# Rescheduling the gate sums in the attention step: product buffers exchanged, and query-gate work moved on Pool, Vector and Scalar

A Trainium2 kernel in raw Bass, reviewed for correctness before it was run.

## The reference

~~~python
import numpy as np
import jax
import jax.numpy as jnp
def _softmax(x, axis=-1):
    return jax.nn.softmax(x, axis=axis)
def _gelu(x):
    return jax.nn.gelu(x, approximate=True)
def _silu(x):
    return jax.nn.silu(x)
def _sigmoid(x):
    return jax.nn.sigmoid(x)
def _layernorm(x, axis=-1, eps=1e-05):
    m = jnp.mean(x, axis=axis, keepdims=True)
    v = jnp.var(x, axis=axis, keepdims=True)
    return (x - m) / jnp.sqrt(v + eps)
def _scatter_add(tgt, idx, src, axis=0):
    return tgt.at[idx].add(src)
def _segment_sum(src, seg, n):
    return jax.ops.segment_sum(src, seg, n)
kernel_name = 'mk_perceiver_d1_seqx_r2_fb670f'
def setup_inputs(seed: int=0):
    np.random.seed(seed)
    _w = jnp.asarray
    def _rec_inputs():
        import jax
        import jax.numpy as jnp
        _rk = jax.random.key(seed)
        x = 7.22e-05 + 1 * jax.random.normal(jax.random.fold_in(_rk, 1), (8, 64, 512), jnp.float32)
        _lenS = 64 - jax.random.randint(jax.random.fold_in(_rk, 7), (8,), 0, max(1, 64 // 4) + 1, jnp.int32)
        _lenS2 = 1601 - jax.random.randint(jax.random.fold_in(_rk, 8), (8,), 0, max(1, 1601 // 4) + 1, jnp.int32)
        _ctx_1024P = jax.random.normal(jax.random.fold_in(_rk, 11), (8, 16, 512), jnp.float32)
        _ctx_1024c = jax.random.dirichlet(jax.random.fold_in(_rk, 511), 0.3 * jnp.ones((16,), jnp.float32), (8, 1601))
        _ctx_1024t = jnp.einsum('bsk,bkd->bsd', _ctx_1024c, _ctx_1024P)
        _ctx_1024t = _ctx_1024t * jax.lax.rsqrt(jnp.mean(jnp.square(_ctx_1024t)) + 1e-12) * 0.953939
        ctx_1024 = 4.13588e-05 + 0.999923 * (_ctx_1024t + 0.3 * jax.random.normal(jax.random.fold_in(_rk, 611), (8, 1601, 512), jnp.float32))
        return (x, ctx_1024)
    x, ctx_1024 = _rec_inputs()
    def _L0_xattn_setup():
        import jax, jax.numpy as jnp
        import numpy as np
        B, S, D_IN, D_MODEL = (4, 1024, 512, 512)
        key = jax.random.key(seed)
        ks = jax.random.split(key, 9)
        return {'q': jax.random.normal(ks[0], (B, S, D_IN), jnp.float32), 'k': jax.random.normal(ks[1], (B, S, D_IN), jnp.float32), 'v': jax.random.normal(ks[2], (B, S, D_IN), jnp.float32), 'Wq': jax.random.normal(ks[3], (D_IN, D_MODEL), jnp.float32) * 0.02, 'bq': jax.random.normal(ks[4], (D_MODEL,), jnp.float32) * 0.02, 'Wk': jax.random.normal(ks[5], (D_IN, D_MODEL), jnp.float32) * 0.02, 'bk': jax.random.normal(ks[6], (D_MODEL,), jnp.float32) * 0.02, 'Wv': jax.random.normal(ks[7], (D_IN, D_MODEL), jnp.float32) * 0.02, 'bv': jax.random.normal(ks[8], (D_MODEL,), jnp.float32) * 0.02}
    _L0_xattn_all = _L0_xattn_setup()
    _L0_xattn_in = {k: v for k, v in _L0_xattn_all.items() if k in ('Wq', 'bq', 'Wk', 'bk', 'Wv', 'bv')}
    del _L0_xattn_all
    def _L0_attn_setup():
        import jax, jax.numpy as jnp
        import numpy as np
        DIM = 512
        HEADS = 16
        HEAD_DIM = DIM // HEADS
        THRESH = 0.29514
        SHARP = 15.0
        LN_EPS = 1e-05
        NORM_EPS = 1e-12
        def _l2norm(t):
            n = jnp.sqrt(jnp.sum(t * t, axis=-1, keepdims=True))
            return t / jnp.maximum(n, NORM_EPS)
        key = jax.random.key(seed)
        ks = jax.random.split(key, 8)
        s = 1.0 / np.sqrt(DIM)
        sg = 1.0 / np.sqrt(HEAD_DIM)
        return {'x': jax.random.normal(ks[0], (2, 1024, DIM), dtype=jnp.float32), 'Wq': jax.random.uniform(ks[1], (DIM, DIM), jnp.float32, -s, s), 'Wk': jax.random.uniform(ks[2], (DIM, DIM), jnp.float32, -s, s), 'Wv': jax.random.uniform(ks[3], (DIM, DIM), jnp.float32, -s, s), 'gq': jax.random.uniform(ks[4], (HEAD_DIM,), jnp.float32, -sg, sg), 'gk': jax.random.uniform(ks[5], (HEAD_DIM,), jnp.float32, -sg, sg), 'Wo': jax.random.uniform(ks[6], (DIM, DIM), jnp.float32, -s, s), 'bo': jax.random.uniform(ks[7], (DIM,), jnp.float32, -s, s), 'ln_w': jnp.ones((DIM,), jnp.float32), 'ln_b': jnp.zeros((DIM,), jnp.float32)}
    _L0_attn_all = _L0_attn_setup()
    _L0_attn_in = {k: v for k, v in _L0_attn_all.items() if k in ('Wq', 'Wk', 'Wv', 'gq', 'gk', 'Wo', 'bo', 'ln_w', 'ln_b')}
    del _L0_attn_all
    def _L0_ffn_setup():
        import jax, jax.numpy as jnp
        import numpy as np
        B, S, H, I, E = (2, 2048, 512, 256, 8)
        key = jax.random.key(seed)
        ks = jax.random.split(key, 5)
        scale_h = 1.0 / np.sqrt(H)
        scale_i = 1.0 / np.sqrt(I)
        return {'hidden_states': jax.random.normal(ks[0], (B, S, H), dtype=jnp.float32), 'gate_w': jax.random.normal(ks[1], (E, H), dtype=jnp.float32) * scale_h, 'w_gate': jax.random.normal(ks[2], (E, I, H), dtype=jnp.float32) * scale_h, 'w_up': jax.random.normal(ks[3], (E, I, H), dtype=jnp.float32) * scale_h, 'w_down': jax.random.normal(ks[4], (E, H, I), dtype=jnp.float32) * scale_i}
    _L0_ffn_all = _L0_ffn_setup()
    _L0_ffn_in = {k: v for k, v in _L0_ffn_all.items() if k in ('gate_w', 'w_gate', 'w_up', 'w_down')}
    del _L0_ffn_all
    return {'x': x, 'ctx_1024': ctx_1024, 'L0_xattn_Wq': _L0_xattn_in['Wq'], 'L0_xattn_bq': _L0_xattn_in['bq'], 'L0_xattn_Wk': _L0_xattn_in['Wk'], 'L0_xattn_bk': _L0_xattn_in['bk'], 'L0_xattn_Wv': _L0_xattn_in['Wv'], 'L0_xattn_bv': _L0_xattn_in['bv'], 'L0_attn_Wq': _L0_attn_in['Wq'], 'L0_attn_Wk': _L0_attn_in['Wk'], 'L0_attn_Wv': _L0_attn_in['Wv'], 'L0_attn_gq': _L0_attn_in['gq'], 'L0_attn_gk': _L0_attn_in['gk'], 'L0_attn_Wo': _L0_attn_in['Wo'], 'L0_attn_bo': _L0_attn_in['bo'], 'L0_attn_ln_w': _L0_attn_in['ln_w'], 'L0_attn_ln_b': _L0_attn_in['ln_b'], 'L0_ffn_gate_w': _L0_ffn_in['gate_w'], 'L0_ffn_w_gate': _L0_ffn_in['w_gate'], 'L0_ffn_w_up': _L0_ffn_in['w_up'], 'L0_ffn_w_down': _L0_ffn_in['w_down']}
def reference(x, ctx_1024, L0_xattn_Wq, L0_xattn_bq, L0_xattn_Wk, L0_xattn_bk, L0_xattn_Wv, L0_xattn_bv, L0_attn_Wq, L0_attn_Wk, L0_attn_Wv, L0_attn_gq, L0_attn_gk, L0_attn_Wo, L0_attn_bo, L0_attn_ln_w, L0_attn_ln_b, L0_ffn_gate_w, L0_ffn_w_gate, L0_ffn_w_up, L0_ffn_w_down):
    import jax
    import jax.numpy as jnp
    def _L0_xattn_ref(q, k, v, Wq, bq, Wk, bk, Wv, bv):
        import jax, jax.numpy as jnp
        import numpy as np
        B, S, D_IN, D_MODEL = (4, 1024, 512, 512)
        qp = jnp.einsum('bsd,de->bse', q, Wq) + bq
        kp = jnp.einsum('bsd,de->bse', k, Wk) + bk
        vp = jnp.einsum('bsd,de->bse', v, Wv) + bv
        scale = 1.0 / jnp.sqrt(jnp.asarray(kp.shape[-1], jnp.float32))
        logits = jnp.einsum('bqe,bke->bqk', qp, kp) * scale
        attn = jax.nn.softmax(logits, axis=-1)
        return jnp.einsum('bqk,bke->bqe', attn, vp)
    def _L0_attn_ref(x, Wq, Wk, Wv, gq, gk, Wo, bo, ln_w, ln_b):
        import jax, jax.numpy as jnp
        import numpy as np
        DIM = 512
        HEADS = 16
        HEAD_DIM = DIM // HEADS
        THRESH = 0.29514
        SHARP = 15.0
        LN_EPS = 1e-05
        NORM_EPS = 1e-12
        def _l2norm(t):
            n = jnp.sqrt(jnp.sum(t * t, axis=-1, keepdims=True))
            return t / jnp.maximum(n, NORM_EPS)
        B, T, D = x.shape
        mu = jnp.mean(x, axis=-1, keepdims=True)
        var = jnp.mean((x - mu) ** 2, axis=-1, keepdims=True)
        x_norm = (x - mu) / jnp.sqrt(var + LN_EPS) * ln_w + ln_b
        def split_heads(t):
            return t.reshape(B, T, HEADS, HEAD_DIM).transpose(0, 2, 1, 3)
        q = _l2norm(split_heads(x_norm @ Wq))
        k = _l2norm(split_heads(x_norm @ Wk))
        v = split_heads(x @ Wv)
        align = jnp.einsum('bhtd,bhsd->bhts', q, k)
        resonance = jax.nn.sigmoid((align - THRESH) * SHARP)
        gate_q = jnp.einsum('bhtd,d->bht', q, gq)
        gate_k = jnp.einsum('bhsd,d->bhs', k, gk)
        modulation = resonance * gate_q[..., :, None] * gate_k[..., None, :]
        collapse = jnp.einsum('bhts,bhsd->bhtd', modulation, v)
        collapse = collapse.transpose(0, 2, 1, 3).reshape(B, T, D)
        return collapse @ Wo + bo
    def _L0_ffn_ref(hidden_states, gate_w, w_gate, w_up, w_down):
        import jax, jax.numpy as jnp
        import numpy as np
        B, S, H, I, E = (2, 2048, 512, 256, 8)
        b, s, h = hidden_states.shape
        x = hidden_states.reshape(-1, h)
        logits = x @ gate_w.T
        top_v = jnp.max(logits, axis=-1)
        sel = jnp.argmax(logits, axis=-1)
        rw = jax.nn.sigmoid(top_v)
        out = jnp.zeros_like(x)
        n_exp = gate_w.shape[0]
        for e in range(n_exp):
            mask = (sel == e).astype(x.dtype)
            xs = x * (rw * mask)[:, None]
            g = xs @ w_gate[e].T
            u = xs @ w_up[e].T
            out = out + u * jax.nn.silu(g) @ w_down[e].T
        return out.reshape(b, s, h)
    x = x + _L0_xattn_ref(_layernorm(x, axis=-1), ctx_1024, ctx_1024, L0_xattn_Wq, L0_xattn_bq, L0_xattn_Wk, L0_xattn_bk, L0_xattn_Wv, L0_xattn_bv)
    x = x + _L0_attn_ref(_layernorm(x, axis=-1), L0_attn_Wq, L0_attn_Wk, L0_attn_Wv, L0_attn_gq, L0_attn_gk, L0_attn_Wo, L0_attn_bo, L0_attn_ln_w, L0_attn_ln_b)
    x = x + _L0_ffn_ref(_layernorm(x, axis=-1), L0_ffn_gate_w, L0_ffn_w_gate, L0_ffn_w_up, L0_ffn_w_down)
    return x
_drawn_inputs = setup_inputs
def setup_inputs(seed=0):
    import zlib
    import numpy as np
    out = dict(_drawn_inputs(seed))
    spreads = {'L0_attn_ln_w': (1.0, 0.6), 'L0_attn_ln_b': (0.0, 0.8)}
    factors = {'L0_xattn_bq': 26.568,
     'L0_xattn_bk': 64.0,
     'L0_attn_Wq': 2.787,
     'L0_attn_Wk': 8.0,
     'L0_attn_Wv': 8.0,
     'L0_attn_gq': 4.586,
     'L0_attn_gk': 3.283,
     'L0_attn_Wo': 8.0,
     'L0_attn_bo': 8.0}
    for name, (base, spread) in spreads.items():
        noise = np.random.default_rng([zlib.crc32(name.encode()), seed]).standard_normal(out[name].shape)
        drawn = base * np.exp(spread * noise) if base else spread * noise
        out[name] = jnp.asarray(drawn.astype(out[name].dtype))
    for name, factor in factors.items():
        out[name] = (out[name] * factor).astype(out[name].dtype)
    return out
~~~

## The kernel before

This version passed the check below.

Parts that the change does not touch are left out, as marked.

~~~python
from contextlib import ExitStack
import concourse.bass as bass
from concourse import mybir
B, S, D = 8, 64, 512
KEYS = 1601
P = 128
DC = D // P
PAIRS = B // 2
FULL = KEYS // P
TAIL = KEYS - FULL * P
KT = FULL + 1
GT = 2
GROUPS = -(-KT // GT)
Q = 32
QUADS = P // Q
BLOCKS = GT * P // Q
SLOT_OF = {1: 0, 2: 1, 3: 2, 4: 0, 5: 1}
SPLIT_PARTS = ((1, 2), (3,), (4,), (5,))
EARLY = 2
TURN_FIRST = 6
CHUNKS = [(0, 4), (4, 8), (8, FULL), (FULL, KT)]
NCH = len(CHUNKS)
# ... lines 23 to 39 left out
FIRST = Order((0, 4, 5, 6, 1, 2, 3), (1, 2, 3))
NEXT = Order((1, 2, 0, 3, 4, 5, 6), (1, 2, 3, 4, 5))
BIAS_AT = {8: (0, 2), 10: (2, 3), 12: (3, 4)}
HEADS, HD = 16, 32
HPC = P // HD
THRESH, SHARP = 0.29514, 15.0
EPS = 1e-5
NORM_EPS = 1e-12
E, I = 8, 256
IC = I // P
WIDE, NARROW = 64, 32
SLOTS = WIDE + NARROW
TILES = [[(P // WIDE * f + j, WIDE * j, WIDE) for j in range(P // WIDE)] for f in range(E * WIDE // P)]
TILES += [[(P // NARROW * f + j, NARROW * j, NARROW) for j in range(P // NARROW)] for f in range(E * NARROW // P)]
NT = len(TILES)
EROWS = 512
MAXR = -(-EROWS // SLOTS)
OWN = 2
NVEC = 4
ROWV = 2 * D + 2 * HD
STEPS = ("sum", "on", "y", "stats", "norm", "a2", "v", "q", "k", "kT", "turn", "align0", "align1", "bd", "gT", "col", "o",
         "hnorm", "h", "route", "rank")
BY_SCORES = {0: ("sum",), 1: ("on",), 2: ("y",), 3: ("stats",), 4: ("norm",), 5: ("a2",), 6: ("v", "q", "k"), 7: ("kT",),
             8: ("turn",), 9: ("align0",), 10: ("align1",), 11: ("bd", "gT"), 12: ("col",)}
BY_MAX = ("o",)
BY_SUMS = {1: ("hnorm", "h"), 2: ("route",), 3: ("rank",)}
LAST_SCORES = {0: ("sum",), 1: ("on",), 2: ("y",), 3: ("stats",), 4: ("norm",), 5: ("a2",), 6: ("v",), 8: ("q",)}
LAST_MAX = ("k",)
LAST_SUMS = {0: ("kT",), 2: ("turn",)}
_B, _L = PAIRS - 2, PAIRS - 1
ENDING = ((_L, "sum"), (_B, "align0"), (_L, "on"), (_B, "align1"), (_B, "bd"), (_L, "y"), (_L, "stats"), (_B, "gT"),
# ... lines 71 to 73 left out
FILL = {(_B, "col"): 10, (_L, "a2"): 4, (_L, "turn"): 4, (_L, "col"): 4, (_B, "h"): 6, (_B, "route"): 4, (_L, "h"): 4,
        (_L, "rank"): 4}
TOKEN_FILL = 25
NUM_MOVES = NCH // 2
AFTER = dict(zip(STEPS, STEPS[1:] + ("end",)))
LINKS = {"sum": 1, "stats": 2, "q": 1, "k": 1, "turn": 1, "o": 2, "route": 5, "rank": 2}
LINK_AT = {}
ATT_LINKS = 0
# ... lines 82 to 85 left out
SOFT_LINKS = NCH + 2
COUNT_LINKS = 3
ROUND_LINKS = 4 + NT
def program(nc, A):
    f32, f16, i32 = mybir.dt.float32, mybir.dt.float16, mybir.dt.int32
    ALU, ACT, AX = mybir.AluOpType, mybir.ActivationFunctionType, mybir.AxisListType
    scale = float(D) ** -0.5
    ctx = ExitStack()
    with ctx:
        def sb(name, shape, dt=f32):
            return ctx.enter_context(nc.sbuf_tensor(name + "_sb", shape, dt))
        def sem(name):
            return ctx.enter_context(nc.semaphore(name))
        CTX = sb("CTX", [P, 2 * KT * D])
        ctxb = CTX[:, :].rearrange("p (k t d) -> p k t d", k=2, t=KT)
        CT = sb("CT", [P, 2 * 2 * DC * GT * P])
        ctxT = CT[:, :].rearrange("p (a k c n) -> p a k c n", a=2, k=2, c=DC)
        iotaS = CT[:, 0:NT * P]
        PR = sb("PR", [P, KEYS + KT * P])
# ... lines 105 to 107 left out
        QK = sb("QK", [P, DC * B * S])
# ... lines 109 to 113 left out
        WV = sb("WV", [P, DC * D])
        wv = WV[:, :].rearrange("p (c n) -> p c n", c=DC)
        AW = sb("AW", [P, 3 * DC * D])
        awq, awk, awv = (AW[:, i * DC * D:(i + 1) * DC * D].rearrange("p (c n) -> p c n", c=DC) for i in range(3))
        AO = sb("AO", [P, DC * D])
        awo = AO[:, :].rearrange("p (c n) -> p c n", c=DC)
        WQK = sb("WQK", [P, 2 * DC * D])
        wq = WQK[:, 0:DC * D].rearrange("p (c n) -> p c n", c=DC)
        wkT = WQK[:, DC * D:2 * DC * D].rearrange("p (c n) -> p c n", c=DC)
        qmask = WQK[:, 0:DC * HPC * P].rearrange("p (c j n) -> p c j n", c=DC, j=HPC)
        resbd = WQK[:, DC * D:DC * D + HEADS * P].rearrange("p (h n) -> p h n", h=HEADS)
        XW = DC * 2 * I + IC * D
        FF = sb("FF", [P, OWN * XW])
        split = FF[:, :].rearrange("p (k b d) -> p k b d", k=2, d=P)
        xall = AW[:, 0:PAIRS * D].rearrange("p (a d) -> p a d", a=PAIRS)
        xn = AW[:, PAIRS * D:2 * PAIRS * D].rearrange("p (a d) -> p a d", a=PAIRS)
        xnT = AW[:, 2 * PAIRS * D:3 * PAIRS * D].rearrange("p (c n) -> p c n", c=DC)
        qpT = AO[:, :].rearrange("p (c n) -> p c n", c=DC)
        places = [(FF[:, e * XW:e * XW + DC * 2 * I], FF[:, e * XW + DC * 2 * I:(e + 1) * XW]) for e in range(OWN)]
        places += [(CTX[:, e * XW:e * XW + DC * 2 * I], CTX[:, e * XW + DC * 2 * I:(e + 1) * XW]) for e in range(4)]
        places += [(WV[:, :], CTX[:, 4 * XW:4 * XW + IC * D])]
        places += [(WQK[:, 0:DC * 2 * I], WQK[:, DC * 2 * I:XW])]
        wgu = [g.rearrange("p (c n) -> p c n", c=DC) for g, _ in places]
        wdn = [d.rearrange("p (c n) -> p c n", c=IC) for _, d in places]
        got = [AW[:, f * 2 * D:(f + 1) * 2 * D] for f in range(NT)]
        def tile(name):
            return sb(name, [P, D])
        qcur, qcurP = (sb(n, [P, DC, P]) for n in ("qcur", "qcurP"))
        xrow, x1_own, a2, sq, vs_own, qh, kh = (tile(n) for n in ("xrow", "x1", "a2", "sq", "vs", "qh", "kh"))
        rawT_own, normT_own = (sb(n, [P, DC, P]) for n in ("rawT", "normT"))
        x1_l, vs_l = (CT[:, NT * P + i * D:NT * P + (i + 1) * D] for i in range(2))
        rawT_l, normT_l = (CT[:, NT * P + i * D:NT * P + (i + 1) * D].rearrange("p (c n) -> p c n", c=DC) for i in range(2, 4))
        yout = [a2, kh]
        a2_l, sq_l, qh_l, kh_l = (QK[:, i * D:(i + 1) * D] for i in range(4))
        res = sb("res", [P, DC, HPC * S])
        qg, kg = (res[:, 2 * i:2 * i + 2, :].rearrange("p c (j d) -> p (c j) d", d=HD) for i in range(2))
        XR_own = sb("XR", [P, 2 * D])
        XR_l = CT[:, NT * P + 4 * D:NT * P + 6 * D]
        gwT = sb("gwT", [P, DC, E])
        vec = sb("vec", [P, NVEC, DC])
        rowv = sb("rowv", [P, ROWV])
        bv, bo = rowv[:, 0:D], rowv[:, D:2 * D]
        ident = sb("ident", [P, P])
        before = sb("before", [P, P], f16)
        ones16 = sb("ones16", [P, P], f16)
        token = sb("token", [P, PAIRS], f16)
        desc = sb("desc", [P, E])
        ebase = sb("ebase", [P, E])
        halves = sb("halves", [P, 3])
        nhalf = sb("nhalf", [P, 2 * HEADS])
        mx = sb("mx", [P, NCH + 3])
        esum = sb("esum", [P, NCH + 2])
        call = sb("call", [P, PAIRS])
        ccur = sb("ccur", [P, 1])
        st = sb("st", [P, PAIRS, 6])
        mv = sb("mv", [P, PAIRS, 2])
        ratio = sb("ratio", [P, 1])
        rstd = sb("rstd", [P, PAIRS])
        ss = sb("ss", [P, 2 * HEADS])
        rn = sb("rn", [P, 2 * HEADS])
        graw = sb("graw", [P, HEADS])
        gates = sb("gates", [P, 2 * HEADS])
        sm = sb("sm", [P, 4])
        rt = sb("rt", [P, 2, E])
# ... lines 178 to 188 left out
        def bank(name, n=1):
            return ctx.enter_context(nc.psum_tensor(name, [P, n * 512], f32))
        TR = [bank("TR0"), bank("TR1")]
        SC = bank("SC", 3)
        ST = bank("ST")
        AB = [bank("A0"), bank("A1")]
# ... lines 195 to 200 left out
        def rows_of(p):
            return (a2_l, sq_l, qh_l, kh_l) if is_last(p) else (a2[:, :], sq[:, :], qh[:, :], kh[:, :])
        def gates_of(p):
            return rows_of(p)[3], rows_of(p)[2].rearrange("p (c n) -> p c n", c=DC)
# ... lines 205 to 211 left out
        scratch = nc.dram_tensor("rows", (B * S, 2 * D), f32, kind="Internal").ap()
        names = """passed x_in0 x_in1 wq_in wkT_in vec_in rowv_in wv_in aq_in ak_in av_in awo_in gwT_in
            half_made part_made const_made qg_made kg_made qg_sum bias_made ln0_eps ln0_pow xn_made xnT_turned xnT_made
            qp_made qp_moved qk_made qk_moved c_made c_moved masks_zeroed
            qcur_made qcurP_made ccur_made keysT_made turned0 turned1 moved0 moved1 scored shift_made exp_made pv_chunk rsum_made on_made on_turned pvt_made
            x_loaded xbv_made y_made x1_made x1b_made var1 pow1
            a2_made ratio_made a2_turned rawT_made normT_made v_made v_moved q_made q_sq ssq powq qh_made
            k_made k_sq ssk powk k_moved gates_made vp_made q_turned qmask_act qmask_dve
            k_turned kT_made al_made scaled_made res_made resbd_made col_made gq_made gq_turned gqT_made cgT_made
# ... lines 221 to 251 left out
        def slot_free(eng, p, pos):
            earlier(eng, "scored", GROUPS * p + (pos - 1 if pos else 0))
        def move_keys(eng, copy, p, k, t):
            if t is None:
                return
# ... lines 257 to 259 left out
            slot_free(eng, p, pos)
            copy(ctxT[:, pos % 2, k, :, (t % GT) * P:(t % GT) * P + w], turned_bank(TR[k])[:, :, 0:w]).then_inc(s[f"moved{k}"], 1)
        def move_numerators(eng, copy, p, c):
            lo, hi = CHUNKS[c]
            w = P if c < NCH - 1 else TAIL
            eng.wait_ge(s[f"turned{c % 2}"], numerators_moved(p, c // 2 + 1))
            copy(probs[0:w, lo:hi, :], TR[c % 2][0:w, 0:(hi - lo) * P].rearrange("p (t q) -> p t q", q=P)).then_inc(s[f"moved{c % 2}"], 1)
        @block.sync
        def _(sp):
# ... lines 269 to 365 left out
        def _(pool):
# ... lines 367 to 384 left out
            g.iota(token[:], pattern=[[P, PAIRS]], base=1, channel_multiplier=1,
                   allow_small_or_imprecise_dtypes=True).then_inc(s["const_made"], 1)
            pool.dma_start(rowv[:], A["rowv"].partition_broadcast(P)).then_inc(s["rowv_in"], 16)
            pool.dma_start(gwT[:], A["gwT"]).then_inc(s["gwT_in"], 16)
            for i in range(2):
# ... lines 390 to 397 left out
                earlier(pool, "shift_made", p)
                g.tensor_copy(ccur[:], call[:, bass.ds(p, 1)]).then_inc(s["ccur_made"], 1)
            def add_bv(p):
                pool.wait_ge(s["x_loaded"], 16 * p + 16)
                g.tensor_tensor(xrow[:], xrow[:], bv, ALU.add).then_inc(s["xbv_made"], 1)
            def attention(p, step):
                x1, vs, rawT, normT, XR, A0, A1 = places_of(p)
                a2, sq, qh, kh = rows_of(p)
                gq, gqT = gates_of(p)
                if step == "norm":
                    pool.wait_ge(s["half_made"], 3)
                    pool.wait_ge(s["var1"], 3 * p + 3)
                    g.tensor_tensor(rstd[:, 0:3], rstd[:, 0:3], halves[:], ALU.pow).then_inc(s["pow1"], 1)
                elif step == "a2":
                    pool.wait_ge(s["a2_made"], p + 1)
                    g.tensor_tensor(x1[:, :], x1[:, :], bo, ALU.add).then_inc(s["x1b_made"], 1)
                elif step == "q":
                    pool.wait_ge(s["ssq"], p + 1)
                    g.tensor_tensor(rn[:, 0:HEADS], ss[:, 0:HEADS], nhalf[:, 0:HEADS], ALU.pow).then_inc(s["powq"], 1)
                elif step == "k":
                    earlier(pool, "resbd_made", 4 * p)
                    pool.wait_ge(s["qh_made"], p + 1)
                    g.tensor_tensor(qg, qh[:, :].rearrange("p (h d) -> p h d", h=HEADS),
                                    rowv[:, 2 * D:2 * D + HD].unsqueeze(1).to_broadcast([P, HEADS, HD]), ALU.mult).then_inc(s["qg_made"], 1)
                    pool.wait_ge(s["k_moved"], p + 1)
                    g.tensor_tensor(kg, kh[:, :].rearrange("p (h d) -> p h d", h=HEADS),
                                    rowv[:, 2 * D + HD:].unsqueeze(1).to_broadcast([P, HEADS, HD]), ALU.mult).then_inc(s["kg_made"], 1)
                    pool.wait_ge(s["ssk"], p + 1)
                    g.tensor_tensor(rn[:, HEADS:], ss[:, HEADS:], nhalf[:, HEADS:], ALU.pow).then_inc(s["powk"], 1)
                elif step == "turn":
                    pool.wait_ge(s["gates_made"], p + 1)
                    pool.wait_ge(s["v_moved"], p + 1)
                    v3 = vs[:, :].rearrange("p (h d) -> p h d", h=HEADS)
                    g.tensor_tensor(v3, v3, gates[:, HEADS:].unsqueeze(2).to_broadcast([P, HEADS, HD]), ALU.mult).then_inc(s["vp_made"], 1)
                elif step == "hnorm":
                    pool.wait_ge(s["var3"], p + 1)
                    g.tensor_tensor(rstd[:, 3:4], rstd[:, 3:4], nhalf[:, 0:1], ALU.pow).then_inc(s["pow3"], 1)
                elif step == "rank" and not is_last(p):
                    pool.wait_ge(s["rank_made"], p + 1)
                    g.tensor_tensor(onesum[:], onesum[:], onehot[:], ALU.add).then_inc(s["sum_hot"], 1)
            pair_queries(0)
            pair_bias(0)
            pool.wait_ge(s["rowv_in"], 16)
            pool.wait_ge(s["qk_made"], 2 * DC)
            g.memset(WQK[:], 0.0).then_inc(s["masks_zeroed"], 1)
            with pool.Fori(1, PAIRS - 1) as p:
                pair_queries(p)
                pair_bias(p)
                add_bv(p - 1)
                for step in STEPS:
                    attention(p - 1, step)
# ... lines 449 to 482 left out
        def _(act):
            a = nc.scalar
            def move_x0(t):
                act.wait_ge(s["xnT_turned"], t + 1)
                a.copy(xnT[:, :, t * P:(t + 1) * P], turned_bank(TR[t % 2])).then_inc(s["xnT_made"], 1)
            act.wait_ge(s["bias_made"], 1)
            a.activation(primed[:], tbias[:], ACT.Exp)
            for half in range(2):
                if half == 0:
                    move_x0(0)
                    move_x0(1)
                    act.wait_ge(s["vec_in"], 16)
                for m in range(DC):
                    if half == 0 and m == DC - 1:
                        move_x0(2)
                        move_x0(3)
                    act.wait_ge(s["qp_made"], DC * half + m + 1)
                    a.activation(qpT[:, m, 2 * P * half:2 * P * (half + 1)], AB[m % 2][:, 0:2 * P], ACT.Identity,
                                 bias=vec[:, 0, m:m + 1]).then_inc(s["qp_moved"], 1)
            def move_qk(first, m):
                n = slice(0, P) if first else slice(P, PAIRS * P)
                act.wait_ge(s["qk_made"], (m if first else DC + m) + 1)
                a.copy(qk[:, m, n], AB[m % 2][:, n]).then_inc(s["qk_moved"], 1)
            for m in range(DC):
                move_qk(True, m)
            def next_queries(p, last, chunks=range(DC)):
                act.wait_ge(s["qk_moved"], 2 * DC)
                act.wait_ge(s["scored"], GROUPS * (p - 1) + last)
                for m in chunks:
                    for j in range(QUADS):
                        a.copy(qcurP[m * Q:(m + 1) * Q, j, :], qk[j * Q:(j + 1) * Q, m, bass.ds(p * P, P)]).then_inc(s["qcurP_made"], 1)
            def exponentials(p):
                act.wait_ge(s["shift_made"], p + 1)
# ... lines 516 to 520 left out
            def attention(p, step):
                x1, vs, rawT, normT, XR, A0, A1 = places_of(p)
                a2, sq, qh, kh = rows_of(p)
                gq, gqT = gates_of(p)
                if step == "sum":
                    act.wait_ge(s["rsum_made"], p + 1)
                    act.wait_ge(s["pv_chunk"], NCH * (p + 1))
                    a.activation(sq, ST[:, :], ACT.Identity, scale=esum[:, NCH + 1:NCH + 2]).then_inc(s["on_made"], 1)
                elif step == "on":
                    act.wait_ge(s["on_turned"], p + 1)
                    a.copy(rawT[:, :, :], turned_bank(A1)).then_inc(s["pvt_made"], 1)
                elif step == "a2":
                    act.wait_ge(s["a2_turned"], p + 1)
                    a.copy(rawT[:, :, :], turned_bank(A1)).then_inc(s["rawT_made"], 1)
                elif step == "v":
                    act.wait_ge(s["v_made"], p + 1)
                    act.wait_ge(s["ratio_made"], p + 1)
                    a.activation(vs[:, :], v_bank(p), ACT.Identity, scale=ratio[:, 0:1]).then_inc(s["v_moved"], 1)
                elif step == "q":
                    act.wait_ge(s["q_made"], p + 1)
                    a.activation(sq, A1[:, :], ACT.Square).then_inc(s["q_sq"], 1)
                elif step == "k":
                    act.wait_ge(s["k_made"], p + 1)
                    a.copy(kh, A0[:, :]).then_inc(s["k_moved"], 1)
                    act.wait_ge(s["ssq"], p + 1)
                    a.activation(sq, A0[:, :], ACT.Square).then_inc(s["k_sq"], 1)
                elif step == "kT":
                    act.wait_ge(s["k_turned"], p + 1)
                    a.copy(rawT[:, :, :], turned_bank(A0)).then_inc(s["kT_made"], 1)
                elif step == "turn":
                    act.wait_ge(s["q_turned"], p + 1)
                    for j in range(2):
                        q = slice(HD * j, HD * (j + 1))
                        a.copy(qmask[q, :, j, :], turned_bank(A1)[q, :, :]).then_inc(s["qmask_act"], 1)
                    act.wait_ge(s["gates_made"], p + 1)
                    a.copy(gq.rearrange("p (h d) -> p h d", h=HEADS),
                           gates[:, 0:HEADS].unsqueeze(2).to_broadcast([P, HEADS, HD])).then_inc(s["gq_made"], 1)
                elif step in ("align0", "align1"):
                    half = int(step[-1])
                    act.wait_ge(s["scaled_made"], 2 * p + half + 1)
                    a.activation(res[:, 2 * half:2 * half + 2, :], res[:, 2 * half:2 * half + 2, :], ACT.Tanh,
                                 scale=SHARP / 2, bias=tbias[:, 0:1]).then_inc(s["res_made"], 1)
                elif step == "gT":
                    act.wait_ge(s["gq_turned"], p + 1)
                    a.copy(gqT, turned_bank(A1)).then_inc(s["gqT_made"], 1)
                elif step == "h":
                    act.wait_ge(s["h_turned"], p + 1)
                    a.copy(normT[:, :, :], turned_bank(A1)).then_inc(s["hT_made"], 1)
                elif step == "route":
                    act.wait_ge(s["top_made"], p + 1)
                    a.activation(sm[:, 2:3], sm[:, 0:1], ACT.Exp, scale=-1.0).then_inc(s["en_made"], 1)
            for t in FIRST.tiles[:GT]:
                move_keys(act, a.copy, 0, 0, t)
            move_qk(False, 0)
            move_qk(False, 1)
            for t in FIRST.tiles[GT:]:
                move_keys(act, a.copy, 0, 0, t)
            act.wait_ge(s["c_made"], 1)
            a.copy(call[:], AB[1][:, 0:PAIRS]).then_inc(s["c_moved"], 1)
            exponentials(0)
            move_qk(False, 2)
            move_qk(False, 3)
            for c in range(0, NCH, 2):
                move_numerators(act, a.copy, 0, c)
            next_queries(1, FIRST.at[FIRST.split[-1]] + 1)
            def pair(p, by_scores, by_max, by_sums):
                for u in range(2 * GROUPS):
                    for step in by_scores.get(u, ()):
                        attention(p - 1, step)
                    move_keys(act, a.copy, p, 0, NEXT.tile(u))
                exponentials(p)
                for step in by_max:
                    attention(p - 1, step)
                move_numerators(act, a.copy, p, 0)
                for c in range(NCH):
                    if c in (0, 3) and not is_last(p):
# ... lines 597 to 599 left out
                    if c % 2 and c + 1 < NCH:
                        move_numerators(act, a.copy, p, c + 1)
            with act.Fori(1, PAIRS - 1) as p:
                pair(p, BY_SCORES, BY_MAX, BY_SUMS)
# ... lines 604 to 608 left out
            with act.Fori(0, nr) as r:
                for f in range(NT):
# ... lines 611 to 614 left out
                    act.wait_ge(s["hact_turned"], NT * r + f + 1)
                    a.copy(hactT, hact_bank.rearrange("p (c n) -> p c n", c=IC)).then_inc(s["hactT_made"], 1)
        @block.vector
        def _(dve):
# ... lines 619 to 631 left out
            for i in range(2):
                dve.wait_ge(s[f"x_in{i}"], 16)
                for t in range(2 * i, 2 * i + 2):
                    link(v.bn_stats(st[:, t, :], xall[:, t, :]))
                    link(v.bn_aggr(mv[:, t, :], st[:, t, :]))
                v.tensor_scalar(rstd[:, 2 * i:2 * i + 2], mv[:, 2 * i:2 * i + 2, 1], EPS, None, ALU.add).then_inc(s["ln0_eps"], 1)
                dve.wait_ge(s["ln0_pow"], i + 1)
                for t in range(2 * i, 2 * i + 2):
                    v.tensor_scalar(xn[:, t, :], xall[:, t, :], mv[:, t, 0:1], rstd[:, t:t + 1], ALU.subtract, ALU.mult).then_inc(s["xn_made"], 1)
            def turn_split(p, grp):
                if grp is None:
# ... lines 643 to 655 left out
            def maximum(p, c):
                o = order_of(p)
                link, _ = linker("soft_chain", SOFT_LINKS * p + o.maxima.index(c))
                dve.wait_ge(s["scored"], GROUPS * p + o.ready[c])
                link(v.tensor_reduce(mx[:, c:c + 1], chunk_scores[c], AX.X, ALU.max))
            def shift(p):
                for c in order_of(p).maxima:
                    if c not in order_of(p).max_at.values():
                        maximum(p, c)
                link, n = linker("soft_chain", SOFT_LINKS * p + NCH)
                link(v.tensor_reduce(mx[:, NCH:NCH + 1], mx[:, 0:NCH], AX.X, ALU.max))
                dve.wait_ge(s["ccur_made"], p + 1)
                link(v.tensor_tensor(mx[:, NCH + 1:NCH + 2], mx[:, NCH:NCH + 1], ccur[:], ALU.add))
                v.tensor_scalar(mx[:, NCH + 2:NCH + 3], mx[:, NCH + 1:NCH + 2], ccur[:, 0:1], -scale,
                                ALU.subtract, ALU.mult).then_inc(s["shift_made"], 1)
                assert n[0] + NCH == SOFT_LINKS
            def heads(x):
                return x.rearrange("p (h d) -> p h d", h=HEADS)
            links_made = [ATT_LINKS * (PAIRS - 2)]
            def attention(p, step):
                x1, vs, rawT, normT, XR, A0, A1 = places_of(p)
                a2, sq, qh, kh = rows_of(p)
                gq, gqT = gates_of(p)
                def start(k):
                    return linker("att_chain", links_made[0] if isinstance(p, int) else ATT_LINKS * p + LINK_AT[k])
# ... lines 681 to 684 left out
                if step == "sum":
                    dve.wait_ge(s["exp_made"], NCH * (p + 1))
                    link(v.tensor_reduce(esum[:, NCH:NCH + 1], esum[:, 0:NCH], AX.X, ALU.add))
                    v.reciprocal(esum[:, NCH + 1:NCH + 2], esum[:, NCH:NCH + 1]).then_inc(s["rsum_made"], 1)
                elif step == "y":
                    dve.wait_ge(s["y_made"], p + 1)
                    dve.wait_ge(s["xbv_made"], p + 1)
                    v.tensor_tensor(x1[:, :], A0[:, :], xrow[:], ALU.add).then_inc(s["x1_made"], 1)
                elif step == "stats":
                    dve.wait_ge(s["x1_made"], p + 1)
                    statistics(link, x1[:, :], 0)
                    v.tensor_scalar(rstd[:, 0:1], mv[:, 0, 1:2], EPS, None, ALU.add).then_inc(s["var1"], 1)
                    for i in range(1, 3):
                        v.tensor_scalar(rstd[:, i:i + 1], mv[:, 0, 1:2], 1.0 + EPS, EPS * EPS, ALU.mult, ALU.add).then_inc(s["var1"], 1)
                elif step == "norm":
                    dve.wait_ge(s["pow1"], p + 1)
                    v.tensor_scalar(a2, x1[:, :], mv[:, 0, 0:1], rstd[:, 1:2], ALU.subtract, ALU.mult).then_inc(s["a2_made"], 1)
                    v.tensor_tensor(ratio[:], rstd[:, 0:1], rstd[:, 2:3], ALU.mult).then_inc(s["ratio_made"], 1)
                elif step == "a2":
                    dve.wait_ge(s["rawT_made"], p + 1)
                    for c in range(DC):
                        v.tensor_scalar(normT[:, c, :], rawT[:, c, :], vec[:, 2, c:c + 1], vec[:, 3, c:c + 1],
                                        ALU.mult, ALU.add).then_inc(s["normT_made"], 1)
                elif step == "q":
                    dve.wait_ge(s["q_sq"], p + 1)
                    link(v.tensor_reduce(ss[:, 0:HEADS], heads(sq), AX.X, ALU.add))
                    v.tensor_scalar(ss[:, 0:HEADS], ss[:, 0:HEADS], NORM_EPS ** 2, None, ALU.max).then_inc(s["ssq"], 1)
                elif step == "k":
                    dve.wait_ge(s["powq"], p + 1)
                    v.tensor_tensor(heads(qh), heads(A1[:, :]), rn[:, 0:HEADS].unsqueeze(2).to_broadcast([P, HEADS, HD]),
                                    ALU.mult).then_inc(s["qh_made"], 1)
                    dve.wait_ge(s["k_sq"], p + 1)
                    link(v.tensor_reduce(ss[:, HEADS:], heads(sq), AX.X, ALU.add))
                    v.tensor_scalar(ss[:, HEADS:], ss[:, HEADS:], NORM_EPS ** 2, None, ALU.max).then_inc(s["ssk"], 1)
                elif step == "turn":
                    dve.wait_ge(s["masks_zeroed"], 1)
                    dve.wait_ge(s["q_turned"], p + 1)
                    for j in range(2, HPC):
                        q = slice(HD * j, HD * (j + 1))
                        v.tensor_copy(qmask[q, :, j, :], turned_bank(A1)[q, :, :]).then_inc(s["qmask_dve"], 1)
                    dve.wait_ge(s["qg_made"], p + 1)
                    v.tensor_reduce(gates[:, 0:HEADS], qg, AX.X, ALU.add).then_inc(s["qg_sum"], 1)
                    dve.wait_ge(s["kg_made"], p + 1)
                    link(v.tensor_reduce(graw[:], kg, AX.X, ALU.add))
                    dve.wait_ge(s["powk"], p + 1)
                    dve.wait_ge(s["qg_sum"], p + 1)
                    v.tensor_tensor(gates[:, HEADS:], graw[:], rn[:, HEADS:], ALU.mult).then_inc(s["gates_made"], 1)
                elif step in ("align0", "align1"):
                    half = int(step[-1])
                    hs = HEADS // 2
                    dve.wait_ge(s["al_made"], 2 * p + half + 1)
                    v.tensor_tensor(res[:, 2 * half:2 * half + 2, :].rearrange("p c (j t) -> p (c j) t", t=S),
                                    (A0, A1)[half][:, :].rearrange("p (h t) -> p h t", t=S),
                                    rn[:, HEADS + hs * half:HEADS + hs * (half + 1)].unsqueeze(2).to_broadcast([P, hs, S]),
                                    ALU.mult).then_inc(s["scaled_made"], 1)
                elif step == "bd":
                    hs = HEADS // 2
                    for h in range(2):
                        dve.wait_ge(s["res_made"], 2 * p + h + 1)
                        for k in range(2):
                            q = slice(S * k, S * (k + 1))
                            v.tensor_scalar(resbd[q, hs * h:hs * (h + 1), q],
                                            res[q, 2 * h:2 * h + 2, :].rearrange("p c (j t) -> p (c j) t", t=S),
                                            1.0, 0.5, ALU.add, ALU.mult).then_inc(s["resbd_made"], 1)
                elif step == "col":
                    dve.wait_ge(s["col_made"], p + 1)
                    dve.wait_ge(s["gqT_made"], p + 1)
                    v.tensor_tensor(rawT[:, :, :], turned_bank(A0), gqT, ALU.mult).then_inc(s["cgT_made"], 1)
                elif step == "o":
                    dve.wait_ge(s["o_made"], p + 1)
                    dve.wait_ge(s["x1b_made"], p + 1)
                    if not is_last(p):
                        dve.wait_ge(s["xr_free"], 16 * p + 16)
                    v.tensor_tensor(XR[:, D:], A0[:, :], x1[:, :], ALU.add).then_inc(s["x2_made"], 1)
                    dve.wait_ge(s["x2_made"], p + 1)
                    statistics(link, XR[:, D:], 1)
                    v.tensor_scalar(rstd[:, 3:4], mv[:, 1, 1:2], EPS, None, ALU.add).then_inc(s["var3"], 1)
                elif step == "hnorm":
                    dve.wait_ge(s["pow3"], p + 1)
                    v.tensor_scalar(XR[:, 0:D], XR[:, D:], mv[:, 1, 0:1], rstd[:, 3:4], ALU.subtract, ALU.mult).then_inc(s["h_made"], 1)
                elif step == "route":
                    dve.wait_ge(s["lg_made"], p + 1)
                    v.tensor_reduce(sm[:, 0:1], A0[:, 0:E], AX.X, ALU.max).then_inc(s["top_made"], 1)
                    dve.wait_ge(s["top_made"], p + 1)
                    link(v.tensor_scalar(rt[:, 0, :], A0[:, 0:E], sm[:, 0:1], None, ALU.is_equal))
                    link(v.tensor_tensor(rt[:, 0, :], rt[:, 0, :], desc[:], ALU.mult))
                    link(v.tensor_reduce(sm[:, 1:2], rt[:, 0, :], AX.X, ALU.max))
                    v.tensor_scalar(onehot[:], rt[:, 0, :], sm[:, 1:2], None, ALU.is_equal).then_inc(s["hot_made"], 1)
                    dve.wait_ge(s["en_made"], p + 1)
                    link(v.tensor_scalar(sm[:, 2:3], sm[:, 2:3], 1.0, None, ALU.add))
                    link(v.reciprocal(sm[:, 3:4], sm[:, 2:3]))
                    dve.wait_ge(s["h_turned"], p + 1)
                    v.tensor_scalar(XR[:, 0:D], XR[:, 0:D], sm[:, 3:4], None, ALU.mult).then_inc(s["xr_made"], 1)
                elif step == "rank":
                    dve.wait_ge(s["rank_made"], p + 1)
                    link(v.tensor_tensor(rt[:, 1, :], A1[:, 0:E], ebase[:], ALU.add))
                    link(v.tensor_tensor(rt[:, 1, :], rt[:, 1, :], onehot[:], ALU.mult))
                    v.tensor_reduce(slot[:, bass.ds(p, 1)], rt[:, 1, :], AX.X, ALU.add).then_inc(s["slot_made"], 1)
                    if not is_last(p):
                        dve.wait_ge(s["sum_hot"], p + 1)
# ... lines 785 to 794 left out
            for u in range(2 * GROUPS):
# ... lines 796 to 798 left out
                move_keys(dve, v.tensor_copy, 0, 1, FIRST.tile(u))
# ... lines 800 to 804 left out
            def pair(p, by_scores, by_max, by_sums):
                for u in range(2 * GROUPS):
# ... lines 807 to 814 left out
                    move_keys(dve, v.tensor_copy, p, 1, NEXT.tile(u))
# ... lines 816 to 846 left out
            link(v.tensor_reduce(cnt[:, 1:2], cnt[:, 2:2 + MAXR - 1], AX.X, ALU.add))
            v.tensor_scalar(rounds[0:1, 0:1], cnt[0:1, 1:2], 1.0, None, ALU.add).then_inc(s["rounds_made"], 1)
            assert n[0] == COUNT_LINKS
            dve.wait_ge(s["rounds_made"], 1)
            nr = dve.value_load(rounds[0:1, 0:1], min_val=1, max_val=MAXR)
            with dve.Fori(0, nr) as r:
                link, n = linker("round_chain", COUNT_LINKS + ROUND_LINKS * r)
                dve.wait_ge(s["tok_made"], r + 1)
                link(v.tensor_reduce(tok[:, 2, :], ST[:, 0:PAIRS * NT].rearrange("p (i f) -> p f i", i=PAIRS), AX.X, ALU.add))
                v.tensor_scalar(idxg[:], tok[:, 2, :], -1.0, 0.0, ALU.add, ALU.max).then_inc(s["idxg_made"], 1)
                link(v.tensor_scalar(tok[:, 0, :], tok[:, 2, :], 0.0, 2.0 * B * S, ALU.is_equal, ALU.mult))
                link(v.tensor_scalar(tok[:, 1, :], tok[:, 2, :], -1.0, None, ALU.add))
                v.tensor_tensor(idxs[:], tok[:, 0, :], tok[:, 1, :], ALU.add).then_inc(s["idxs_made"], 1)
                dve.wait_ge(s["pick_made"], PAIRS * r + PAIRS)
                link(v.tensor_scalar(slot[:], slot[:], float(-SLOTS), None, ALU.add))
# ... lines 862 to 866 left out
                def finish(f):
                    dve.wait_ge(s["y2_made"], NT * r + f + 1)
                    if f >= 2:
                        dve.wait_ge(s_stored[f % 2], 16 * ((NT // 2) * r + f // 2))
                    v.tensor_tensor(yout[f % 2][:, :], down_bank[f % 2], got[f][:, D:], ALU.add).then_inc(s["yout_made"], 1)
                move_x(0)
                for f in range(NT):
# ... lines 874 to 877 left out
                    link(v.scalar_tensor_tensor(out=gate_t, in0=gate_t, scalar=1.0, in1=gate, op0=ALU.add, op1=ALU.mult))
                    v.scalar_tensor_tensor(out=hact, in0=gate_t, scalar=0.5, in1=up, op0=ALU.mult, op1=ALU.mult).then_inc(s["act_made"], 1)
                    if f + 1 < NT:
                        move_x(f + 1)
# ... lines 882 to 890 left out
        def _(pe):
# ... lines 892 to 907 left out
            for half in range(2):
# ... lines 909 to 911 left out
                pe.wait_ge(s["wq_in"], 16)
                pe.wait_ge(s["xnT_made"], 2 * half + 2)
                for m in range(DC):
                    if half == 0 and m == DC - 1:
# ... lines 916 to 942 left out
            for m in range(DC):
                bring(True, m)
            def score(p, pos, half):
                o = order_of(p)
                grp = o.groups[pos]
# ... lines 948 to 991 left out
            def attention(p, step):
# ... lines 993 to 1021 left out
                elif step == "turn":
                    pe.wait_ge(s["qh_made"], p + 1)
                    turn_rows(A1, qh, P).then_inc(s["q_turned"], 1)
                elif step in ("align0", "align1"):
                    half = int(step[-1])
# ... lines 1027 to 1036 left out
                elif step == "gT":
                    pe.wait_ge(s["gq_made"], p + 1)
                    pe.wait_ge(s["scaled_made"], 2 * p + 2)
                    turn_rows(A1, gq, P).then_inc(s["gq_turned"], 1)
                elif step == "col":
                    pe.wait_ge(s["resbd_made"], 4 * p + 4)
# ... lines 1043 to 1078 left out
            def scores(p, by_scores):
# ... lines 1080 to 1085 left out
                for u in range(2 * GROUPS):
                    for step in by_scores.get(u, ()):
                        attention(p - 1, step)
                    turn_keys(p, o.tile(u))
# ... lines 1090 to 1180 left out
def kernel(**inputs):
# ... lines 1182 to 1202 left out
    A = {k: nc.dram_tensor(k, v.shape, mybir.dt.from_np(v.dtype), kind="ExternalInput").ap() for k, v in arrays.items()}
    A["out"] = nc.dram_tensor("out", (B * S, D), mybir.dt.float32, kind="ExternalOutput").ap()
# ... lines 1205 to 1208 left out
~~~

## The change

The change takes the query-gate work off the path that leads to `gates_made` and the alignment scores. Pool forms `kg` and the key norms first and `qg` afterwards. Vector reduces `qg` only after it has scaled the first alignment half, and Scalar broadcasts the query gate into `gq` after the first Tanh. `kg` and `qg` exchange halves of `res`, so that the first alignment half overwrites the product already consumed and `qg` survives until the second half is written.

~~~diff
--- before.py
+++ after.py
@@ -145,9 +145,9 @@
         rawT_l, normT_l = (CT[:, NT * P + i * D:NT * P + (i + 1) * D].rearrange("p (c n) -> p c n", c=DC) for i in range(2, 4))
         yout = [a2, kh]
         a2_l, sq_l, qh_l, kh_l = (QK[:, i * D:(i + 1) * D] for i in range(4))
         res = sb("res", [P, DC, HPC * S])
-        qg, kg = (res[:, 2 * i:2 * i + 2, :].rearrange("p c (j d) -> p (c j) d", d=HD) for i in range(2))
+        kg, qg = (res[:, 2 * i:2 * i + 2, :].rearrange("p c (j d) -> p (c j) d", d=HD) for i in range(2))
         XR_own = sb("XR", [P, 2 * D])
         XR_l = CT[:, NT * P + 4 * D:NT * P + 6 * D]
         gwT = sb("gwT", [P, DC, E])
         vec = sb("vec", [P, NVEC, DC])
@@ -415,16 +415,16 @@
                     pool.wait_ge(s["ssq"], p + 1)
                     g.tensor_tensor(rn[:, 0:HEADS], ss[:, 0:HEADS], nhalf[:, 0:HEADS], ALU.pow).then_inc(s["powq"], 1)
                 elif step == "k":
                     earlier(pool, "resbd_made", 4 * p)
-                    pool.wait_ge(s["qh_made"], p + 1)
-                    g.tensor_tensor(qg, qh[:, :].rearrange("p (h d) -> p h d", h=HEADS),
-                                    rowv[:, 2 * D:2 * D + HD].unsqueeze(1).to_broadcast([P, HEADS, HD]), ALU.mult).then_inc(s["qg_made"], 1)
                     pool.wait_ge(s["k_moved"], p + 1)
                     g.tensor_tensor(kg, kh[:, :].rearrange("p (h d) -> p h d", h=HEADS),
                                     rowv[:, 2 * D + HD:].unsqueeze(1).to_broadcast([P, HEADS, HD]), ALU.mult).then_inc(s["kg_made"], 1)
                     pool.wait_ge(s["ssk"], p + 1)
                     g.tensor_tensor(rn[:, HEADS:], ss[:, HEADS:], nhalf[:, HEADS:], ALU.pow).then_inc(s["powk"], 1)
+                    pool.wait_ge(s["qh_made"], p + 1)
+                    g.tensor_tensor(qg, qh[:, :].rearrange("p (h d) -> p h d", h=HEADS),
+                                    rowv[:, 2 * D:2 * D + HD].unsqueeze(1).to_broadcast([P, HEADS, HD]), ALU.mult).then_inc(s["qg_made"], 1)
                 elif step == "turn":
                     pool.wait_ge(s["gates_made"], p + 1)
                     pool.wait_ge(s["v_moved"], p + 1)
                     v3 = vs[:, :].rearrange("p (h d) -> p h d", h=HEADS)
@@ -551,16 +551,17 @@
                     act.wait_ge(s["q_turned"], p + 1)
                     for j in range(2):
                         q = slice(HD * j, HD * (j + 1))
                         a.copy(qmask[q, :, j, :], turned_bank(A1)[q, :, :]).then_inc(s["qmask_act"], 1)
-                    act.wait_ge(s["gates_made"], p + 1)
-                    a.copy(gq.rearrange("p (h d) -> p h d", h=HEADS),
-                           gates[:, 0:HEADS].unsqueeze(2).to_broadcast([P, HEADS, HD])).then_inc(s["gq_made"], 1)
                 elif step in ("align0", "align1"):
                     half = int(step[-1])
                     act.wait_ge(s["scaled_made"], 2 * p + half + 1)
                     a.activation(res[:, 2 * half:2 * half + 2, :], res[:, 2 * half:2 * half + 2, :], ACT.Tanh,
                                  scale=SHARP / 2, bias=tbias[:, 0:1]).then_inc(s["res_made"], 1)
+                    if half == 0:
+                        act.wait_ge(s["qg_sum"], p + 1)
+                        a.copy(gq.rearrange("p (h d) -> p h d", h=HEADS),
+                               gates[:, 0:HEADS].unsqueeze(2).to_broadcast([P, HEADS, HD])).then_inc(s["gq_made"], 1)
                 elif step == "gT":
                     act.wait_ge(s["gq_turned"], p + 1)
                     a.copy(gqT, turned_bank(A1)).then_inc(s["gqT_made"], 1)
                 elif step == "h":
@@ -721,14 +722,11 @@
                     dve.wait_ge(s["q_turned"], p + 1)
                     for j in range(2, HPC):
                         q = slice(HD * j, HD * (j + 1))
                         v.tensor_copy(qmask[q, :, j, :], turned_bank(A1)[q, :, :]).then_inc(s["qmask_dve"], 1)
-                    dve.wait_ge(s["qg_made"], p + 1)
-                    v.tensor_reduce(gates[:, 0:HEADS], qg, AX.X, ALU.add).then_inc(s["qg_sum"], 1)
                     dve.wait_ge(s["kg_made"], p + 1)
                     link(v.tensor_reduce(graw[:], kg, AX.X, ALU.add))
                     dve.wait_ge(s["powk"], p + 1)
-                    dve.wait_ge(s["qg_sum"], p + 1)
                     v.tensor_tensor(gates[:, HEADS:], graw[:], rn[:, HEADS:], ALU.mult).then_inc(s["gates_made"], 1)
                 elif step in ("align0", "align1"):
                     half = int(step[-1])
                     hs = HEADS // 2
@@ -736,8 +734,11 @@
                     v.tensor_tensor(res[:, 2 * half:2 * half + 2, :].rearrange("p c (j t) -> p (c j) t", t=S),
                                     (A0, A1)[half][:, :].rearrange("p (h t) -> p h t", t=S),
                                     rn[:, HEADS + hs * half:HEADS + hs * (half + 1)].unsqueeze(2).to_broadcast([P, hs, S]),
                                     ALU.mult).then_inc(s["scaled_made"], 1)
+                    if half == 0:
+                        dve.wait_ge(s["qg_made"], p + 1)
+                        v.tensor_reduce(gates[:, 0:HEADS], qg, AX.X, ALU.add).then_inc(s["qg_sum"], 1)
                 elif step == "bd":
                     hs = HEADS // 2
                     for h in range(2):
                         dve.wait_ge(s["res_made"], 2 * p + h + 1)
~~~

## The check

The check is the build for the chip, then a run in the instruction-level simulator with its race detector on. The run must end, and the outputs must be finite and agree with the reference within bounds. The ways it can end:

A. it passes
B. a data race: two accesses to the same memory (SBUF, PSUM or DRAM) that nothing orders, a PSUM bank conflict among them
C. a semaphore race: a wait that different increments can meet, or an increment or clear that is not ordered with a wait and can change what the wait sees
D. deadlock or hang: instructions wait on each other for ever, whether the build finds the cycle, the simulator stops, or the run times out
E. NaN or inf turns up in an output or on the way
F. wrong values: finite, but they differ from the reference by more than the check allows
G. a read of memory that was never written or still holds another tile's data, or an access out of bounds
H. the build refuses the kernel: no space, an operand or instruction that the hardware rules do not allow, or a check of the builder such as low-precision accumulation
I. the chip stops the program with an error

## The review, before the run

**`res`, first half (now `kg`).** Pool writes `res[:, 0:2]` after `earlier(pool, "resbd_made", 4 * p)`, so the previous pair's `resbd` reads are finished. Vector waits for `kg_made` and reduces under `link(...)`. The use of `link` before dependent unlinked instructions, as in `shift`, implies that it waits for completion at once. The `align0` product then overwrites a buffer whose read has completed. Without the exchange, the delayed `qg` would have been destroyed here.

**`res`, second half (now `qg`).** Pool writes `res[:, 2:4]` after the same `resbd_made` wait. Vector reads it after `dve.wait_ge(s["qg_made"], p + 1)`. In `align0`, Scalar's Tanh and Vector's scaling touch only `res[:, 0:2]`, which is disjoint. The `align1` product then overwrites `res[:, 2:4]`.

That overwrite follows the `qg` reduction on the same engine, and Vector no longer waits on `qg_sum`. The only visible wait before it is `al_made >= 2 * p + 2`, and no visible line makes that depend on the reduction. This is a write after a read on one in-order engine. The same-engine hazard measured in the Trainium skill's page "VectorE: DVE Perf Modes" is a read after a write.

The passing version seems to contain the same pattern. `slot_made` reads `rt[:, 1, :]`, and the next pair's `rank` rewrites it with no visible wait on `slot_made`, although some lines there are hidden. This place deserves the least trust.

**`gates[:, 0:HEADS]`.** Vector writes it in `align0` and increments `qg_sum`. Scalar waits for `qg_sum >= p + 1` before the copy, which is a direct completion signal. The removed Vector wait existed so that `gates_made` also covered this column range, as it seems. `gates_made` now needs to cover only `gates[:, HEADS:]`, which Pool reads in `turn`. The next pair's write follows `gqT_made`, which Vector awaits in `col`.

**`gq` in `kh`.** Scalar overwrites `kh` without waiting for `gates_made`. The earlier readers are Pool's `kg` product and PE's turn of `kh`. Vector waited for `kg_made` in `turn`, before it issued the reduction that raises `qg_sum`, so `qg_sum` carries that order. Scalar itself waited for `k_turned` in `kT`.

**`gqT` in `qh`.** Pool's `qg` product now reads `qh` later. The overwrite comes after `gq_turned`, hence after `gq_made`, `qg_sum` and `qg_made`. PE's turn of `qh` was awaited through `q_turned`.

**`sq` and `rn`.** The lost `gates_made` wait on Scalar is replaced by `scaled_made`, which Vector raises after the linked reductions of `sq`. The `rn` columns keep `powq` and `powk` as before.

**Counts.** `qg_made`, `qg_sum`, `kg_made`, `gates_made` and `gq_made` still rise once per pair. With `PAIRS = 4`, the waits at `p + 1` run from 1 to 4. The moved reduction was never a link, so `LINKS["turn"] = 1` and the chain bases hold.

**Deadlock.** Pool's `k` step waits for `k_moved`, `ssk` and `qh_made`. Vector raises `qh_made` before `ssk`, so placing `qg` last adds no cycle. Vector's wait for `qg_made` needs nothing later from Vector. Scalar's wait for `qg_sum` needs `al_made` for half 0, whose masks and `kT` Scalar and Vector supplied in earlier steps. PE's `gT` runs after both alignment halves. For the `_B` and `_L` interleave in `ENDING`, `res` stays guarded by `resbd_made >= 4 * p`; the hidden rows keep some risk.

**PSUM.** `gT` still waits for `gq_made` and `scaled_made >= 2 * p + 2` before it writes `A1`. No bank changes its readers.

**Shapes and numerics.** Both views are 16 heads by 32 columns in 512 contiguous floats, and the arithmetic is unchanged. No tile is added and no unwritten memory is read.

Chances: A 68%, B 22%, C 2%, D 4%, E 0.5%, F 2%, G 0.5%, H 0.5%, I 0.5%.

Forecast: A

## The result

The version failed with a data race.

~~~text
RaceCondition: Single-core race (core 0)
WRITE(res_sb) without proper synchronization with prior op READ(res_sb) which is DVE instruction #240, but this WRITE is only synchronized with DVE instructions through #238.
Prior Instruction I-1559 : DVE TensorReduce wait:S[qg_made]>=3 out=[dt.float32@gates_sb_set:[[32, 128], [1, 16]]] in=[dt.float32@res_sb_set+512:[[1024, 128], [32, 16], [1, 32]]] op=AluOpType.add axis=AxisListType.X  update:S[qg_sum]++1
Current Instruction I-1561 : DVE TensorTensor wait:S[al_made]>=6 out=[dt.float32@res_sb_set+512:[[1024, 128], [1, 512]]] in=[dt.float32@A1_set:[[512, 128], [1, 512]], dt.float32@rn_sb_set+24:[[32, 128], [1, 8], [0, 64]]] op=AluOpType.mult  update:S[scaled_made]++1
~~~

## The repair

A later version passed the same check. Against the failing version:

~~~diff
--- before.py
+++ after.py
@@ -725,18 +725,20 @@
                         v.tensor_copy(qmask[q, :, j, :], turned_bank(A1)[q, :, :]).then_inc(s["qmask_dve"], 1)
                     dve.wait_ge(s["kg_made"], p + 1)
                     link(v.tensor_reduce(graw[:], kg, AX.X, ALU.add))
                     dve.wait_ge(s["powk"], p + 1)
                     v.tensor_tensor(gates[:, HEADS:], graw[:], rn[:, HEADS:], ALU.mult).then_inc(s["gates_made"], 1)
                 elif step in ("align0", "align1"):
                     half = int(step[-1])
                     hs = HEADS // 2
                     dve.wait_ge(s["al_made"], 2 * p + half + 1)
+                    if half == 1:
+                        dve.wait_ge(s["qg_sum"], p + 1)
                     v.tensor_tensor(res[:, 2 * half:2 * half + 2, :].rearrange("p c (j t) -> p (c j) t", t=S),
                                     (A0, A1)[half][:, :].rearrange("p (h t) -> p h t", t=S),
                                     rn[:, HEADS + hs * half:HEADS + hs * (half + 1)].unsqueeze(2).to_broadcast([P, hs, S]),
                                     ALU.mult).then_inc(s["scaled_made"], 1)
                     if half == 0:
                         dve.wait_ge(s["qg_made"], p + 1)
                         v.tensor_reduce(gates[:, 0:HEADS], qg, AX.X, ALU.add).then_inc(s["qg_sum"], 1)
                 elif step == "bd":
                     hs = HEADS // 2
~~~

## Why

The race is on the second half of `res`, between the `qg` reduction and the second alignment product. Both run on Vector.

**Which trip.** The prior instruction waits for `qg_made>=3`. The code waits for `p + 1`, so `p` is 2. The current instruction waits for `al_made>=6`. With `2 * p + half + 1` and `p = 2`, `half` is 1. Pair 2 is `_B = PAIRS - 2`, so this is the work ordered by `ENDING`.

**Which bytes.** Each chunk of `res` holds `HPC * S = 256` floats, so `res[:, 2:4]` starts at element 512. After the exchange that half is `qg`. The reduction reads `res_sb_set+512`, and the `align1` product writes 512 elements from the same offset.

**The missing order.** In the passing version `qg` was the first half. Vector reduced it in `turn` and then ran `dve.wait_ge(s["qg_sum"], p + 1)` before anything overwrote it. The other reduction, of `kg`, went through `link(...)`. Both reads of `res` therefore had a completion wait before the alignment products.

The change moved the `qg` reduction behind the `align0` product and deleted that wait. It raises `qg_sum`, but in the printed code only Scalar now waits for it. Vector's next use of the bytes waits for `al_made` alone.

The tool counts the reduction as DVE instruction 240 and finds the write ordered only after Vector's work through 238. So the `al_made` wait brings no knowledge that instruction 240 has completed. Issue order on one engine is not accepted as that knowledge.

The visible part of `ENDING` has `(_B, "align0"), (_L, "on"), (_B, "align1")`, and the Vector `attention` shows no branch for `"on"`. No printed line of that stretch supplies a completion wait either.

**The repair.** `if half == 1:` and `dve.wait_ge(s["qg_sum"], p + 1)` stand before the product. `qg_sum` rises once per pair, on completion of this reduction, so for pair 2 the wait is for 3 and is met only when the read of `qg` has ended.

This is a real ordering, not a silencing of the check. It cannot block itself, because the reduction of pair `p` comes earlier in Vector's code than the `align1` product of pair `p`. Restricting it to `half == 1` is also necessary: before the `align0` product the reduction has not been issued, and Vector would wait for its own later instruction. The repair holds no unrelated lines; the exchange of halves and the moved work stay as they were.

**Not settled.** Pairs 0 and 1 take the same two steps, and the printed message names no race there. Other Vector work lies between `align0` and `align1` there, such as `maximum`, and a chain through its semaphores could have ordered the pair, but the evidence does not show which. DVE instruction 238 is not identified, nor is anything with the id I-1560, which falls between the two printed ids.

## On a chip

Nothing shown proves harm on a chip. The Trainium skill's page "VectorE: DVE Perf Modes" measures stale data for a same-engine read after a write without a semaphore, and reports no measurement for a separate later instruction writing what an earlier one reads. If the product did overtake the reduction's read, the query gate in `gates[:, 0:HEADS]` could be wrong, and nothing shown says that the chip would raise an error.

## The review in hindsight

The review found the exact pair of instructions, saw that "Vector no longer waits on `qg_sum`", called it the place that deserves the least trust, and gave B 22%, yet forecast A. The sentence "This is a write after a read on one in-order engine." is true; the step that went wrong is the weight put on it. The review leaned on queue order because the skill page's measured hazard was the other direction, although the check is a race detector and not the chip.

The precedent offered for it does not hold. Between one pair's `slot_made` reduction and the next pair's rewrite of `rt[:, 1, :]`, the loop's step order puts the next pair's `stats`, where `dve.wait_ge(s["x1_made"], p + 1)` waits for a later Vector instruction to complete. Nothing comparable is visible between the two instructions here.

"The removed Vector wait existed so that `gates_made` also covered this column range" names a duty that the wait did not have: `gates_made` is raised by a later Vector instruction, whose completion covers the `qg` reduction too. In the old code the same wait, and the link on the later `kg` reduction, stood between the `qg` reduction and the `align0` product that overwrote `qg`. Asking which completion waits stand between that read and its overwrite after the change would have shown, before any run, that no visible one was left.

## What to carry to other kernels

When a change deletes a wait, list everything after it that it ordered, including overwrites of the buffer whose read it confirmed, and not only the consumer of the result. This race detector did not accept program order on Vector as ordering a write after an earlier read; a wait or an explicit drain must supply that read's completion. When a reader is moved, check that a completion wait still stands between it and the next write of its source. A pattern that passes elsewhere is a precedent only after checking that no wait between its two instructions supplies the order.
